# A change to a kernel

A Trainium2 kernel in Tile for eight cores. Each change is traced through the code before it is run; then its result is given, and at the end why.

## The inputs

From the reference program:

~~~python
kernel_name = 'mk_decoder_preln_d1_seqx_r4_8e9115'
~~~

The reference program's inputs, by name, type and shape, before any split over the cores:

~~~text
x: bfloat16 [2, 1024, 256]
ctx_1024: bfloat16 [2, 77, 256]
L0_attn_Wc_down: bfloat16 [256, 128]
L0_attn_Wq_up: bfloat16 [128, 256]
L0_attn_Wkv_up: bfloat16 [128, 32]
L0_attn_Wc_proj: bfloat16 [256, 256]
L0_xattn_W_qkv: bfloat16 [256, 768]
L0_xattn_b_qkv: bfloat16 [768]
L0_xattn_W_out: bfloat16 [256, 256]
L0_xattn_b_out: bfloat16 [256]
L0_ffn_gate_w: bfloat16 [14, 256]
L0_ffn_w1: bfloat16 [14, 256, 512]
L0_ffn_b1: bfloat16 [14, 512]
L0_ffn_w2: bfloat16 [14, 512, 256]
L0_ffn_b2: bfloat16 [14, 256]
~~~

## The kernel

This version passes the check below. Parts that the changes do not touch are left out, as marked.

~~~python
import numpy as np
# ... lines 2 to 13 stand in the diff
def kernel(tc, ins, outs):
    nc = tc.nc
    bf = ml_dtypes.bfloat16
    p = np.arange(128)
    mk = np.stack([np.where(p[:, None] <= 4 * np.arange(32)[None, :] + i, BIG, 0.0) for i in range(4)])
# ... lines 19 to 27 left out
    ):
        def c(shape, dt, name):
            return cst.tile(shape, dt, name=name)
        def smt():
            return ps.tile([128, 1024], F32, name="S", tag="S")
        def misc():
# ... lines 34 to 40 stand in the diff
            wcd = c([128, 2, 128], BF, "wcd")
            wqu = c([128, 256], BF, "wqu")
            wkvu = c([128, 32], BF, "wkvu")
            ident = c([128, 128], BF, "ident")
            gm = c([128, 8, 256], BF, "gm")
            cmask = c([128, 32], BF, "cmask")
            iota = c([128, 14], F32, "iota")
            xo = c([128, 2, 256], BF, "xo")
# ... lines 49 to 53 left out
            nc.sync.dma_start(out=xo[:], in_=xor_[bass.ds(i4, 1)].rearrange("o p t d -> p (o t) d"))
            nc.scalar.dma_start(out=xt[:, 0:4], in_=xr[:, 0:4])
            nc.scalar.dma_start(out=wqu[:], in_=ins["L0_attn_Wq_up"][:, :])
            wkvu_ = nc.sync.dma_start(out=wkvu[:], in_=ins["L0_attn_Wkv_up"][:, :])
            nc.sync.dma_start(out=xt[:, 4:8], in_=xr[:, 4:8])
            nc.sync.dma_start(out=cmask[:], in_=cmask_d[bass.ds(i4, 1)].rearrange("o p r -> p (o r)"))
            nc.scalar.preload_act_table_set("natural_log_exp_and_others")
            nc.gpsimd.memset(ident[:], 1.0)
            nc.gpsimd.affine_select(ident[:], ident[:], pattern=[[1, 128]], compare_op=OP.is_equal, fill=0.0,
                                    base=0, channel_multiplier=-1)
            gm8 = c([128, 8], F32, "gm8")
            nc.gpsimd.memset(gm8[:], 0.25)
            nc.gpsimd.affine_select(gm8[:], gm8[:], pattern=[[-16, 8]], compare_op=OP.is_ge, fill=0.0,
                                    base=0, channel_multiplier=1)
            nc.gpsimd.affine_select(gm8[:], gm8[:], pattern=[[16, 8]], compare_op=OP.is_ge, fill=0.0,
                                    base=15, channel_multiplier=-1)
            eps = c([128, 1], F32, "eps")
            nc.vector.memset(eps[:], 1e-5)
            ones = c([128, 256], BF, "ones")
            nc.vector.memset(ones[:], 1.0)
            zer = c([128, 272], BF, "zer")
            nc.vector.memset(zer[:], 0.0)
            for g in range(8):
                nc.vector.tensor_scalar(gm[:, g, :], ones[:], gm8[:, g:g + 1], None, op0=OP.mult)
            V = c([128, 8, 17], BF, "V")
            nc.gpsimd.memset(V[:, :, 16:17], 1.0)
            brow = c([128, 128], BF, "brow")
            nc.gpsimd.memset(brow[:], 0.0)
# ... lines 82 to 98 stand in the diff
            nc.sync.dma_start(out=brow[0:56, :], in_=ins["L0_ffn_b1"].rearrange("e (c p) -> (e c) p", p=128))
            nc.sync.dma_start(out=brow[56:60, :], in_=bq[0:512].rearrange("(c p) -> c p", p=128))
            nc.sync.dma_start(out=gw[0:14, :], in_=ins["L0_ffn_gate_w"][:, :])
            nc.sync.dma_start(out=wqkv[:], in_=ins["L0_xattn_W_qkv"].rearrange("(k p) d -> p k d", p=128))
            wcp = c([128, 2, 256], BF, "wcp")
# ... lines 104 to 110 left out
            nc.sync.dma_start(out=b2[0:14, :], in_=ins["L0_ffn_b2"][:, :])
            w1 = c([128, 14, 2, 512], BF, "w1")
            w2 = c([128, 14, 4, 256], BF, "w2")
            for e in range(0, 14, 2):
                nc.sync.dma_start(
                    out=w1[:, e:e + 2], in_=ins["L0_ffn_w1"][e:e + 2].rearrange("e (k p) f -> p e k f", p=128))
                nc.sync.dma_start(
                    out=w2[:, e:e + 2], in_=ins["L0_ffn_w2"][e:e + 2].rearrange("e (k p) d -> p e k d", p=128))
            def evac(eng, dst, src):
                if eng is nc.scalar:
# ... lines 121 to 232 stand in the diff
                pend = []
                nc.tensor.matmul(O[t][:, 0:272], zer[:, 0:128], zer[:, 0:272], start=True, stop=False, skip_group_check=True)
                def pv(j, gs):
                    for g in gs:
                        for h in (g, 8 + g):
                            nc.tensor.matmul(O[t][:, h * 17:(h + 1) * 17], PT[t, j][:, h, :], V[:, j, :],
                                             start=False, stop=(j == 4 * t + 3), skip_group_check=True)
                for j in range(4 * t + 4):
                    lo = max(0, 32 * (j - 4 * t))
                    w = 128 - lo
                    st = {128: 256, 96: 256, 64: 128, 32: 64}[w]
                    n = min(8, 1024 // st)
                    for g0 in range(0, 8, n):
# ... lines 246 to 252 stand in the diff
                            strip = PT[t, j][:].rearrange("p (c g) w -> p c g w", c=2)[:, :, g0:g0 + n, lo:lo + 32]
                            nc.vector.tensor_tensor(
                                strip, strip, cmask[:].unsqueeze(1).unsqueeze(1).to_broadcast([128, 2, n, 32]), op=OP.min)
                        for a in pend:
                            pv(*a)
                        pend = [(j, range(g0, g0 + n))]
                        yield
                for a in pend:
                    pv(*a)
# ... lines 262 to 269 stand in the diff
                nc.tensor.transpose(mb[:, 0:128], brow[:], ident[:])
# ... lines 271 to 283 stand in the diff
                for cc in range(2):
                    for k in range(2):
                        nc.tensor.matmul(m[:, cc * 77:(cc + 1) * 77], wqkv[:, k, 256 + cc * 128:256 + (cc + 1) * 128],
                                         ctxT[:, k, :], start=(k == 0), stop=(k == 1))
                for cc in range(2):
                    nc.vector.tensor_scalar(k2T[:, cc, :], m[:, cc * 77:(cc + 1) * 77], bT[:, 58 + cc:59 + cc], None, op0=OP.add)
                for cc in range(2):
                    nc.gpsimd.tensor_tensor(k2z[:, cc], k2T[:, cc, :].unsqueeze(1).to_broadcast([128, 8, 77]),
                                            gm[:, :, 0:77], op=OP.mult)
                yield
                m = misc()
                for k in range(2):
                    nc.tensor.matmul(m[0:77, 0:256], ctxT[:, k, :], wqkv[:, k, 512:768], start=(k == 0), stop=(k == 1))
# ... lines 297 to 335 stand in the diff
                for cc in range(2):
                    for k in range(2):
                        nc.tensor.matmul(m[:, cc * 128:(cc + 1) * 128], wqkv[:, k, cc * 128:(cc + 1) * 128], xT2[:, k, :],
                                         start=(k == 0), stop=(k == 1))
                for cc in range(2):
                    nc.vector.tensor_scalar(q2[:, cc, :], m[:, cc * 128:(cc + 1) * 128], bT[:, 56 + cc:57 + cc], None,
                                            op0=OP.add)
                yield
                P2 = w_([128, 16, 128], BF, "P2")
                for cc in range(2):
                    S = smt()
                    for g in range(8):
                        nc.tensor.matmul(S[0:77, g * 128:(g + 1) * 128], k2z[:, cc, g, :], q2[:, cc, :], start=True, stop=True)
                    nc.scalar.activation(P2[0:77, cc * 8:(cc + 1) * 8, :], S[0:77, :].rearrange("p (g w) -> p g w", g=8), AF.Exp)
                    yield
# ... lines 351 to 420 stand in the diff
                for _ in g:
                    k += 1
# ... lines 423 to 462 stand in the diff
            cc.remote_dma_broadcast_einops(every[:], mine[:].rearrange("p t d -> p (t d)"), remote_sem=recv, repeat="R p f -> S p R f")
            cc.wait_inc(recv, 16, acquire=[every[:]])
        ev = every[:].rearrange("p (b i) (t d) -> p b i t d", b=2, t=2)
        for b in range(2):
            for t in range(2):
                dst = out[b, t * 512:(t + 1) * 512, :].rearrange("(p i) d -> p i d", i=4)
                nc.sync.dma_start(out=dst, in_=ev[:, b, :, t, :])
~~~

## The check

Each version is built for the chip and then run in the instruction-level simulator with its race detector on. The run must end, and the outputs must be finite and agree with the reference within bounds. A version can fail by a data race, a semaphore race, a deadlock, NaN or inf, wrong values, a read of memory that it has not written, or a refusal by the build. The simulator fills memory that was never written with NaN and refuses most reads of bytes that still belong to an earlier tile. Tile gives a tile its slot at its first write; tiles of one tag take their slots in the order in which the code first writes them, while other ready work may be reordered; a deadlock over slots is found when the kernel is built.

## Change 1, to the kernel above

~~~diff
--- before.py
+++ after.py
@@ -2,12 +2,16 @@
 import ml_dtypes
 import concourse.bass as bass
 from concourse import mybir
+from concourse.dve_ops import TENSOR_ADD_SAT
 BF = mybir.dt.bfloat16
 F32 = mybir.dt.float32
 U16 = mybir.dt.uint16
 AF = mybir.ActivationFunctionType
 OP = mybir.AluOpType
 AX = mybir.AxisListType
+I32 = mybir.dt.int32
+F16 = mybir.dt.float16
+ET = mybir.EngineType
 BIG = 3.0e38
 def input_shard_spec():
     return {"x": ("core_a", None, None), "ctx_1024": ("core_a", None, None)}
@@ -34,7 +38,6 @@
             return ps.tile([128, 512], F32, name="M", tag="M")
         def w_(shape, dt, name):
             return wk.tile(shape, dt, name=name, tag=name)
-        ET = mybir.EngineType
         with tc.manual_schedule():
             xt = c([128, 8, 256], BF, "xt")
             xr = x[0].rearrange("(j p) d -> p j d", p=128)
@@ -82,17 +85,34 @@
             gw = c([128, 256], BF, "gw")
             nc.gpsimd.memset(gw[:], 0.0)
             PT = {}
-            for t in range(2):
-                for j in range(4 * t + 4):
-                    PT[t, j] = c([128, 16, 128], BF, f"PT{t}_{j}")
+            for j in range(4):
+                PT[0, j] = PT[1, 4 + j] = c([128, 16, 128], BF, f"PTd{j}")
+            PT[1, 0] = PT[1, 2] = c([128, 16, 128], BF, "PTa")
+            PT[1, 1] = PT[1, 3] = c([128, 16, 128], BF, "PTb")
             for jj in range(1, 4):
                 nc.gpsimd.memset(PT[0, jj][:, :, 0:32 * jj], 0.0)
             b2 = c([128, 256], BF, "b2")
             nc.gpsimd.memset(b2[:], 0.0)
             nc.gpsimd.iota(iota[:], pattern=[[1, 14]], base=0, channel_multiplier=0,
                            allow_small_or_imprecise_dtypes=True)
-            for jj in range(1, 4):
-                nc.gpsimd.memset(PT[1, 4 + jj][:, :, 0:32 * jj], 0.0)
+            iota5 = c([128, 512], F16, "iota5")
+            xg = c([128, 2, 768], BF, "xg")
+            yT_ = c([128, 2, 768], BF, "yT_")
+            xe = [c([128, 2, 256], BF, f"xe{i}") for i in range(4)]
+            ye = [c([128, 2, 256], BF, f"ye{i}") for i in range(2)]
+            hT = [c([128, 4, 256], BF, f"hT{i}") for i in range(2)]
+            identf = c([128, 128], F32, "identf")
+            tri = c([128, 128], BF, "tri")
+            V2 = c([128, 16, 17], BF, "V2")
+            nc.gpsimd.memset(V2[:, :, 16:17], 1.0)
+            nc.gpsimd.tensor_copy(identf[:], ident[:])
+            nc.gpsimd.memset(tri[:], 1.0)
+            nc.gpsimd.affine_select(tri[:], tri[:], pattern=[[1, 128]], compare_op=OP.is_gt, fill=0.0,
+                                    base=0, channel_multiplier=-1)
+            nc.gpsimd.iota(iota5[:], pattern=[[1, 512]], base=0, channel_multiplier=0, allow_small_or_imprecise_dtypes=True)
+            nc.gpsimd.memset(xg[:, :, 512:768], 0.0)
+            nc.gpsimd.memset(ye[0][:], 0.0)
+            nc.gpsimd.memset(ye[1][:], 0.0)
             wqkv = c([128, 2, 768], BF, "wqkv")
             ctxs = c([128, 256], BF, "ctxs")
             nc.sync.dma_start(out=ctxs[0:77, :], in_=ctx[0])
@@ -121,112 +141,186 @@
                     eng.copy(dst, src)
                 else:
                     eng.tensor_copy(dst, src)
-            def ln_stats(src):
-                st = w_([128, 6], F32, "st")
-                mv = w_([128, 2], F32, "mv")
-                nc.vector.bn_stats(st[:], src)
-                nc.vector.bn_aggr(mv[:], st[:])
-                l = w_([128, 1], F32, "lnl")
-                r = w_([128, 1], F32, "lnr")
-                nc.scalar.activation(l[:], mv[:, 1:2], AF.Ln, bias=eps[:])
-                nc.scalar.activation(r[:], l[:], AF.Exp, scale=-0.5)
-                return mv, r
-            def layer_norm(src, dst):
-                mv, r = ln_stats(src)
-                nc.vector.tensor_scalar(dst, src, mv[:, 0:1], r[:], op0=OP.subtract, op1=OP.mult)
-            def transp2(src, dst, eng):
-                m = misc()
-                mb = m[:].bitcast(BF).rearrange("p (a b) -> p a b", b=128)
+            def rstd_of(dst, var, tmp):
+                nc.scalar.activation(tmp, var, AF.Ln, bias=eps[:])
+                nc.scalar.activation(dst, tmp, AF.Exp, scale=-0.5)
+            xT = c([128, 2, 1024], BF, "xT")
+            stx = c([128, 10, 6], F32, "stx")
+            mvx = c([128, 10, 2], F32, "mvx")
+            rsx = c([128, 10], F32, "rsx")
+            lnx = c([128, 10], F32, "lnx")
+            Krep = c([128, 8, 8, 16], BF, "Krep")
+            kv_ = c([128, 8, 32], F32, "kv_")
+            KT = [c([128, 2, 128], BF, f"KT{j}") for j in range(4)]
+            qz = [c([128, 8, 2, 128], BF, f"qz{t}") for t in range(2)]
+            wsum = c([128, 1], F32, "wsum")
+            wcT = c([128, 256], BF, "wcT")
+            nmean = c([128, 1], F32, "nmean")
+            wcTc = c([128, 256], BF, "wcTc")
+            wqc = c([128, 2, 256], BF, "wqc")
+            wkv = c([128, 2, 32], BF, "wkv")
+            def kt(j):
+                return KT[j // 2][:, j % 2, :]
+            def bn(i):
+                src = xt[:, i, :] if i < 8 else xo[:, i - 8, :]
+                nc.vector.bn_stats(stx[:, i, :], src)
+            def ag(i):
+                nc.vector.bn_aggr(mvx[:, i, :], stx[:, i, :])
+            def xtr(j0):
+                m = misc()
+                mb = m[:].bitcast(BF)[:, 0:512].rearrange("p (k j b) -> p k j b", k=2, j=2)
+                for jj in range(2):
+                    for k in range(2):
+                        nc.tensor.transpose(mb[:, k, jj, :], xt[:, j0 + jj, k * 128:(k + 1) * 128], ident[:])
+                return mb
+            def xtr_evac(eng, mb, j0):
+                evac(eng, xT[:, :, j0 * 128:(j0 + 2) * 128], mb.rearrange("p k j b -> p k (j b)"))
+            def kvmm(j0, n):
+                m = misc()
+                mk_ = m[:, 0:32 * n].rearrange("p (j d) -> p j d", j=n)
+                for jj in range(n):
+                    j = j0 + jj
+                    for k in range(2):
+                        nc.tensor.matmul(mk_[:, jj, :], xT[:, k, j * 128:(j + 1) * 128], wkv[:, k, :],
+                                         start=(k == 0), stop=(k == 1))
+                return mk_
+            def krep(eng, src, j0, n):
+                for jj in range(n):
+                    j = j0 + jj
+                    eng.tensor_scalar(Krep[:, j], src[:, jj, 0:16].unsqueeze(1).to_broadcast([128, 8, 16]),
+                                      rsx[:, j:j + 1], None, op0=OP.mult)
+                eng.tensor_tensor(V[:, j0:j0 + n, 0:16], src[:, :, 16:32],
+                                  rsx[:, j0:j0 + n].unsqueeze(2).to_broadcast([128, n, 16]), op=OP.mult)
+            def krepT(j0):
+                m = misc()
+                mb = m[:].bitcast(BF)[:, 0:256].rearrange("p (j b) -> p j b", j=2)
+                for jj in range(2):
+                    nc.tensor.transpose(mb[:, jj, :], Krep[:, j0 + jj].rearrange("p g d -> p (g d)"), ident[:])
+                return mb
+            def own_tr(t):
+                m = misc()
+                mb = m[:].bitcast(BF)[:, 0:256].rearrange("p (k b) -> p k b", k=2)
+                for k in range(2):
+                    nc.tensor.transpose(mb[:, k, :], xo[:, t, k * 128:(k + 1) * 128], ident[:])
+                return mb
+            def qmm(xoT):
+                m = misc()
+                for k in range(2):
+                    nc.tensor.matmul(m[:, 0:256], xoT[:, k, :], wqc[:, k, :], start=(k == 0), stop=(k == 1))
+                return m[:, 0:256]
+            def tr2(src):
+                m = misc()
+                mb = m[:].bitcast(BF)[:, 0:256].rearrange("p (k b) -> p k b", k=2)
                 for k in range(2):
                     nc.tensor.transpose(mb[:, k, :], src[:, k * 128:(k + 1) * 128], ident[:])
-                evac(eng, dst, mb[:, 0:2, :])
+                return mb
+            def qzmul(t, qT, eng, g, n=2):
+                eng.tensor_tensor(
+                    qz[t][:, g:g + n].rearrange("p g c r -> p g (c r)"),
+                    qT[:].rearrange("p c r -> p (c r)").unsqueeze(1).to_broadcast([128, n, 256]),
+                    gm[:, g:g + n, :], op=OP.mult)
             m = misc()
             mb = m[:].bitcast(BF)
             for k in range(2):
                 nc.tensor.transpose(mb[:, k * 128:(k + 1) * 128], wcd[:, k, :], ident[:])
-            wsum = c([128, 1], F32, "wsum")
-            wcT = c([128, 256], BF, "wcT")
             nc.scalar.activation(wcT[:], mb[:, 0:256], AF.Copy, accum_out=wsum[:])
-            nmean = c([128, 1], F32, "nmean")
             nc.vector.tensor_scalar(nmean[:], wsum[:], 1.0 / 256, None, op0=OP.mult)
-            wcTc = c([128, 256], BF, "wcTc")
+            bn(0)
             nc.vector.tensor_scalar(wcTc[:], wcT[:], nmean[:], None, op0=OP.subtract)
-            wqc = c([128, 2, 256], BF, "wqc")
+            t01 = xtr(0)
             m = misc()
             for k in range(2):
-                nc.tensor.matmul(m[:, k * 256:(k + 1) * 256], wcT[:, k * 128:(k + 1) * 128], wqu[:], start=True, stop=True)
+                nc.tensor.matmul(m[:, k * 256:(k + 1) * 256], wcTc[:, k * 128:(k + 1) * 128], wqu[:], start=True, stop=True)
             nc.scalar.copy(wqc[:], m[:].rearrange("p (k d) -> p k d", k=2))
-            wkv = c([128, 2, 32], BF, "wkv")
+            bn(8)
+            xtr_evac(nc.vector, t01, 0)
             m = misc()
             for k in range(2):
                 nc.tensor.matmul(m[:, k * 32:(k + 1) * 32], wcTc[:, k * 128:(k + 1) * 128], wkvu[:], start=True, stop=True)
+            ot = own_tr(0)
             nc.vector.tensor_copy(wkv[:], m[:, 0:64].rearrange("p (k d) -> p k d", k=2))
-            qz = {}
-            def queries(t, ev):
-                xno = w_([128, 256], BF, "xno")
-                layer_norm(xo[:, t, :], xno[:])
-                yield
-                xnoT = w_([128, 2, 128], BF, "xnoT")
-                transp2(xno[:], xnoT[:], ev)
-                yield
+            ag(0)
+            ag(8)
+            xoT = w_([128, 2, 128], BF, "xoT")
+            nc.vector.tensor_copy(xoT[:], ot)
+            bn(1)
+            mk01 = kvmm(0, 2)
+            q_ps = qmm(xoT)
+            ag(1)
+            rstd_of(rsx[:, 8:9], mvx[:, 8, 1:2], lnx[:, 8:9])
+            rstd_of(rsx[:, 0:2], mvx[:, 0:2, 1], lnx[:, 0:2])
+            qn = w_([128, 256], BF, "qn")
+            nc.scalar.activation(qn[:], q_ps, AF.Copy, scale=rsx[:, 8:9])
+            krep(nc.vector, mk01, 0, 2)
+            kt_ = krepT(0)
+            qt_ = tr2(qn)
+            qT = w_([128, 2, 128], BF, "qT")
+            nc.scalar.copy(qT[:], qt_)
+            nc.vector.tensor_copy(KT[0][:], kt_)
+            qzmul(0, qT, nc.vector, 0)
+            qzmul(0, qT, nc.vector, 2)
+            qzmul(0, qT, nc.gpsimd, 6)
+            qzmul(0, qT, nc.vector, 4)
+            def kv23():
+                mb = xtr(2)
+                xtr_evac(nc.vector, mb, 2)
+                bn(2)
+                bn(3)
+                ag(2)
+                ag(3)
+                yield
+                rstd_of(rsx[:, 2:4], mvx[:, 2:4, 1], lnx[:, 2:4])
+                mk_ = kvmm(2, 2)
+                krep(nc.vector, mk_, 2, 2)
+                yield
+                mb = krepT(2)
+                nc.vector.tensor_copy(KT[1][:], mb)
+                yield
+            def q1():
+                ot = own_tr(1)
+                xoT = w_([128, 2, 128], BF, "xoT")
+                nc.vector.tensor_copy(xoT[:], ot)
+                bn(9)
+                ag(9)
+                yield
+                q_ps = qmm(xoT)
+                rstd_of(rsx[:, 9:10], mvx[:, 9, 1:2], lnx[:, 9:10])
+                qn = w_([128, 256], BF, "qn")
+                nc.vector.tensor_scalar(qn[:], q_ps, rsx[:, 9:10], None, op0=OP.mult)
+                yield
+                qt_ = tr2(qn)
                 qT = w_([128, 2, 128], BF, "qT")
-                m = misc()
-                for cc in range(2):
-                    for k in range(2):
-                        nc.tensor.matmul(m[:, cc * 128:(cc + 1) * 128], wqc[:, k, cc * 128:(cc + 1) * 128], xnoT[:, k, :],
-                                         start=(k == 0), stop=(k == 1))
-                evac(ev, qT[:], m[:, 0:256].rearrange("p (k d) -> p k d", k=2))
-                yield
-                qz[t] = c([128, 8, 2, 128], BF, f"qz{t}")
-                for g in range(0, 8, 2):
-                    nc.vector.tensor_tensor(
-                        qz[t][:, g:g + 2].rearrange("p g c r -> p g (c r)"),
-                        qT[:].rearrange("p c r -> p (c r)").unsqueeze(1).to_broadcast([128, 2, 256]),
-                        gm[:, g:g + 2, :], op=OP.mult)
-                yield
-            xT = c([128, 2, 1024], BF, "xT")
-            st8 = c([128, 8, 6], F32, "st8")
-            mv8 = c([128, 8, 2], F32, "mv8")
-            rs8 = c([128, 8], F32, "rs8")
-            ln8 = c([128, 8], F32, "ln8")
-            Krep = c([128, 8, 8, 16], BF, "Krep")
-            KT = [c([128, 128], BF, f"KT{j}") for j in range(8)]
-            def keys(h, ev):
-                m = misc()
-                mb = m[:].bitcast(BF).rearrange("p (k j b) -> p k j b", k=2, j=4)
-                for jj in range(4):
-                    for k in range(2):
-                        nc.tensor.transpose(mb[:, k, jj, :], xt[:, 4 * h + jj, k * 128:(k + 1) * 128], ident[:])
-                evac(ev, xT[:, :, h * 512:(h + 1) * 512], mb.rearrange("p k j b -> p k (j b)"))
-                yield
-                hs = slice(4 * h, 4 * h + 4)
-                for jj in range(4):
-                    j = 4 * h + jj
-                    nc.vector.bn_stats(st8[:, j, :], xt[:, j, :])
-                    nc.vector.bn_aggr(mv8[:, j, :], st8[:, j, :])
-                nc.scalar.activation(ln8[:, hs], mv8[:, hs, 1], AF.Ln, bias=eps[:])
-                nc.scalar.activation(rs8[:, hs], ln8[:, hs], AF.Exp, scale=-0.5)
-                yield
-                m = misc()
-                mk_ = m[:, 0:128].rearrange("p (j d) -> p j d", j=4)
-                for jj in range(4):
-                    j = 4 * h + jj
-                    for k in range(2):
-                        nc.tensor.matmul(mk_[:, jj, :], xT[:, k, j * 128:(j + 1) * 128], wkv[:, k, :],
-                                         start=(k == 0), stop=(k == 1))
-                for jj in range(4):
-                    j = 4 * h + jj
-                    nc.vector.tensor_scalar(Krep[:, j], mk_[:, jj, 0:16].unsqueeze(1).to_broadcast([128, 8, 16]),
-                                            rs8[:, j:j + 1], None, op0=OP.mult)
-                nc.vector.tensor_tensor(V[:, hs, 0:16], mk_[:, :, 16:32],
-                                        rs8[:, hs].unsqueeze(2).to_broadcast([128, 4, 16]), op=OP.mult)
-                yield
-                m = misc()
-                mb = m[:].bitcast(BF).rearrange("p (j b) -> p j b", j=8)
-                for jj in range(4):
-                    nc.tensor.transpose(mb[:, jj, :], Krep[:, 4 * h + jj].rearrange("p g d -> p (g d)"), ident[:])
-                for jj in range(4):
-                    evac(ev, KT[4 * h + jj][:], mb[:, jj, :])
+                nc.vector.tensor_copy(qT[:], qt_)
+                for g in (0, 2):
+                    qzmul(1, qT, nc.vector, g)
+                for g in (4, 6):
+                    qzmul(1, qT, nc.gpsimd, g)
+                yield
+            def kv47():
+                mb = xtr(4)
+                xtr_evac(nc.vector, mb, 4)
+                bn(4)
+                bn(5)
+                yield
+                mb = xtr(6)
+                xtr_evac(nc.vector, mb, 6)
+                bn(6)
+                bn(7)
+                yield
+                for j in range(4, 8):
+                    ag(j)
+                mk_ = kvmm(4, 4)
+                nc.vector.tensor_copy(kv_[:, 4:8], mk_)
+                yield
+                rstd_of(rsx[:, 4:8], mvx[:, 4:8, 1], lnx[:, 4:8])
+                krep(nc.gpsimd, kv_[:, 4:8], 4, 4)
+                yield
+                yield
+                mb = krepT(4)
+                nc.vector.tensor_copy(KT[2][:], mb)
+                yield
+                mb = krepT(6)
+                nc.vector.tensor_copy(KT[3][:], mb)
                 yield
             O = [po.tile([128, 512], F32, name=f"O{t}") for t in range(2)]
             def attn(t):
@@ -246,7 +340,7 @@
                         S = smt()
                         Sv = S[:, 0:n * st].rearrange("p (g s) -> p g s", g=n)[:, :, 0:2 * w]
                         for q in range(n):
-                            nc.tensor.matmul(Sv[:, q, :], KT[j][:], qz[t][:, g0 + q, :, lo:128], start=True, stop=True)
+                            nc.tensor.matmul(Sv[:, q, :], kt(j), qz[t][:, g0 + q, :, lo:128], start=True, stop=True)
                         dst = PT[t, j][:].rearrange("p (c g) w -> p g c w", c=2)[:, g0:g0 + n, :, lo:128]
                         nc.scalar.activation(dst, Sv.rearrange("p g (c w) -> p g c w", c=2), AF.Exp)
                         if j >= 4 * t:
@@ -262,8 +356,7 @@
                 yield
             bT = c([128, 60], F32, "bT")
             k2z = c([128, 2, 8, 77], BF, "k2z")
-            V2 = c([128, 16, 17], BF, "V2")
-            gT = c([128, 2, 14], BF, "gT")
+            gT = c([128, 2, 14], F32, "gT")
             def xprep():
                 m = misc()
                 mb = m[:].bitcast(BF)
@@ -271,13 +364,9 @@
                 for k in range(2):
                     nc.tensor.transpose(mb[:, 128 + k * 128:128 + k * 128 + 77], ctxs[0:77, k * 128:(k + 1) * 128],
                                         ident[0:77, 0:77])
-                for k in range(2):
-                    nc.tensor.transpose(mb[:, 384 + k * 128:384 + (k + 1) * 128], gw[:, k * 128:(k + 1) * 128], ident[:])
                 nc.vector.tensor_copy(bT[:], mb[:, 0:60])
                 ctxT = c([128, 2, 77], BF, "ctxT")
                 nc.vector.tensor_copy(ctxT[:], mb[:, 128:384].rearrange("p (k b) -> p k b", k=2)[:, :, 0:77])
-                nc.vector.tensor_copy(gT[:], mb[:, 384:640].rearrange("p (k b) -> p k b", k=2)[:, :, 0:14])
-                nc.gpsimd.memset(V2[:, :, 16:17], 1.0)
                 yield
                 k2T = c([128, 2, 77], BF, "k2T")
                 m = misc()
@@ -297,39 +386,66 @@
                 nc.vector.tensor_tensor(V2[0:77, :, 0:16], m[0:77, 0:256].rearrange("p (h d) -> p h d", h=16),
                                         bvb[0:77].rearrange("p (h d) -> p h d", h=16), op=OP.add)
                 yield
+                gsum = c([128, 1], F32, "gsum")
+                nc.vector.reduce_sum(gsum[:], gw[:], axis=AX.X)
+                gmn = c([128, 1], F32, "gmn")
+                nc.vector.tensor_scalar(gmn[:], gsum[:], 1.0 / 256, None, op0=OP.mult)
+                gwc = c([128, 256], F32, "gwc")
+                nc.vector.tensor_scalar(gwc[:], gw[:], gmn[:], None, op0=OP.subtract)
+                yield
+                m = misc()
+                for k in range(2):
+                    nc.tensor.transpose(m[:, k * 128:(k + 1) * 128], gwc[:, k * 128:(k + 1) * 128], identf[:])
+                nc.vector.tensor_copy(gT[:], m[:, 0:256].rearrange("p (k b) -> p k b", k=2)[:, :, 0:14])
+                yield
             x1 = c([128, 2, 256], F32, "x1")
             x2 = c([128, 2, 256], F32, "x2")
             x1b = c([128, 2, 256], F32, "x1b")
-            xnT = c([128, 2, 256], BF, "xnT")
-            acc = c([128, 2, 256], F32, "acc")
-            wgt = c([128, 2, 128], F32, "wgt")
-            wgb = c([128, 2, 128], BF, "wgb")
-            nc.gpsimd.memset(wgb[:], 0.0)
+            hh = c([128, 2, 256], F32, "hh")
+            hb = c([128, 2, 256], F32, "hb")
+            xnb = c([128, 2, 256], BF, "xnb")
+            rzs = c([128, 4, 16], F32, "rzs")
+            OH = c([128, 2, 2, 14], BF, "OH")
+            GT = c([128, 2, 2, 14], BF, "GT")
+            fi = c([128, 2, 2], F32, "fi")
+            wts = c([128, 2, 2], F32, "wts")
             mine = c([128, 2, 256], BF, "mine")
-            def chain(t):
-                def normalize(Oap):
+            P = O[0][:, 384:440]
+            def ln_rstd(src, name):
+                st = w_([128, 6], F32, "st")
+                mv = w_([128, 2], F32, "mv")
+                nc.vector.bn_stats(st[:], src)
+                nc.vector.bn_aggr(mv[:], st[:])
+                return mv
+            def chain(t, ev):
+                def normalize(Oap, idx):
                     Ov = Oap.rearrange("p (h d) -> p h d", h=16)
-                    rz = w_([128, 16], F32, "rz")
-                    nc.vector.reciprocal(rz[:], Ov[:, :, 16])
+                    rz = rzs[:, idx, :]
+                    nc.vector.reciprocal(rz, Ov[:, :, 16])
                     y = w_([128, 16, 16], BF, "y")
-                    nc.vector.tensor_tensor(y[:], Ov[:, :, 0:16], rz[:].unsqueeze(2).to_broadcast([128, 16, 16]), op=OP.mult)
+                    nc.vector.tensor_tensor(y[:], Ov[:, :, 0:16], rz.unsqueeze(2).to_broadcast([128, 16, 16]), op=OP.mult)
                     return y
-                y = normalize(O[t][:, 0:272])
-                yield
+                y = normalize(O[t][:, 0:272], t)
+                yield
+                mb = tr2(y[:].rearrange("p h d -> p (h d)"))
                 yT = w_([128, 2, 128], BF, "yT")
-                transp2(y[:].rearrange("p h d -> p (h d)"), yT[:], nc.vector)
+                evac(ev, yT[:], mb)
                 yield
                 m = misc()
                 for k in range(2):
                     nc.tensor.matmul(m[:, 0:256], yT[:, k, :], wcp[:, k, :], start=(k == 0), stop=(k == 1))
                 nc.vector.tensor_tensor(x1[:, t], m[:, 0:256], xo[:, t], op=OP.add)
                 nc.gpsimd.tensor_tensor(x1b[:, t], x1[:, t], bob[:], op=OP.add)
-                yield
+                mv = ln_rstd(x1[:, t], "a")
+                yield
+                r = w_([128, 2], F32, "r")
+                rstd_of(r[:, 0:1], mv[:, 1:2], r[:, 1:2])
                 xn = w_([128, 256], BF, "xn")
-                layer_norm(x1[:, t], xn[:])
-                yield
+                nc.vector.tensor_scalar(xn[:], x1[:, t], mv[:, 0:1], r[:, 0:1], op0=OP.subtract, op1=OP.mult)
+                yield
+                mb = tr2(xn)
                 xT2 = w_([128, 2, 128], BF, "xT2")
-                transp2(xn[:], xT2[:], nc.vector)
+                evac(ev, xT2[:], mb)
                 yield
                 q2 = w_([128, 2, 128], BF, "q2")
                 m = misc()
@@ -351,70 +467,69 @@
                 m = misc()
                 for h in range(16):
                     nc.tensor.matmul(m[:, h * 17:(h + 1) * 17], P2[0:77, h, :], V2[0:77, h, :], start=True, stop=True)
-                y = normalize(m[:, 0:272])
-                yield
+                y = normalize(m[:, 0:272], 2 + t)
+                yield
+                mb = tr2(y[:].rearrange("p h d -> p (h d)"))
                 yT = w_([128, 2, 128], BF, "yT")
-                transp2(y[:].rearrange("p h d -> p (h d)"), yT[:], nc.vector)
+                evac(ev, yT[:], mb)
                 yield
                 m = misc()
                 for k in range(2):
                     nc.tensor.matmul(m[:, 0:256], yT[:, k, :], wout[:, k, :], start=(k == 0), stop=(k == 1))
                 nc.vector.tensor_tensor(x2[:, t], m[:, 0:256], x1b[:, t], op=OP.add)
                 yield
-                layer_norm(x2[:, t], acc[:, t])
-                yield
-                xh = w_([128, 256], BF, "xh")
-                nc.vector.tensor_copy(xh[:], acc[:, t])
-                xl = w_([128, 256], BF, "xl")
-                nc.vector.tensor_tensor(xl[:], acc[:, t], xh[:], op=OP.subtract)
-                transp2(xh[:], xnT[:, :, t * 128:(t + 1) * 128], nc.vector)
-                xlT = w_([128, 2, 128], BF, "xlT")
-                transp2(xl[:], xlT[:], nc.vector)
-                yield
-                m = misc()
-                for k in range(2):
-                    nc.tensor.matmul(m[:, 0:14], xnT[:, k, t * 128:(t + 1) * 128], gT[:, k, :], start=(k == 0), stop=False)
-                for k in range(2):
-                    nc.tensor.matmul(m[:, 0:14], xlT[:, k, :], gT[:, k, :], start=False, stop=(k == 1))
+                m = misc()
+                for k in range(2):
+                    nc.tensor.transpose(m[:, k * 128:(k + 1) * 128], x2[:, t, k * 128:(k + 1) * 128], identf[:])
+                x2T = w_([128, 256], F32, "x2T")
+                evac(ev, x2T[:], m[:, 0:256])
+                mv = ln_rstd(x2[:, t], "b")
+                yield
+                m = misc()
+                for k in range(2):
+                    nc.tensor.matmul(m[:, 0:14], x2T[:, k * 128:(k + 1) * 128], gT[:, k, :], start=(k == 0), stop=(k == 1))
                 lg = w_([128, 14], F32, "lg")
                 nc.vector.tensor_copy(lg[:], m[:, 0:14])
+                r = w_([128, 2], F32, "r2")
+                rstd_of(r[:, 0:1], mv[:, 1:2], r[:, 1:2])
                 yield
                 m8 = w_([128, 8], F32, "m8")
                 i8 = w_([128, 8], U16, "i8")
                 nc.vector.max(m8[:], lg[:])
                 nc.vector.max_index(i8[:], m8[:], lg[:])
-                fi = w_([128, 2], F32, "fi")
-                nc.vector.tensor_copy(fi[:], i8[:, 0:2])
+                nc.vector.tensor_copy(fi[:, t, :], i8[:, 0:2])
+                io = iota[:].unsqueeze(1).to_broadcast([128, 2, 14])
+                fb = fi[:, t, :].unsqueeze(2).to_broadcast([128, 2, 14])
+                nc.vector.tensor_tensor(OH[:, t], io, fb, op=OP.is_equal)
+                nc.vector.tensor_tensor(GT[:, t], io, fb, op=OP.is_gt)
+                yield
+                if t == 0:
+                    nc.tensor.matmul(P[:, 0:56], zer[:, 0:128], zer[:, 0:56], start=True, stop=False, skip_group_check=True)
+                for k in range(2):
+                    nc.tensor.matmul(P[:, 14 * t:14 * t + 14], tri[:], OH[:, t, k, :], start=False, stop=False, skip_group_check=True)
+                    nc.tensor.matmul(P[:, 42:56], ones[:, 0:128], OH[:, t, k, :], start=False, stop=(t == 1), skip_group_check=True)
+                    if t == 0:
+                        nc.tensor.matmul(P[:, 14:28], ones[:, 0:128], OH[:, t, k, :], start=False, stop=False, skip_group_check=True)
+                    nc.tensor.matmul(P[:, 0:42], ones[:, 0:128], GT[:, t, k, :].unsqueeze(1).to_broadcast([128, 3, 14]),
+                                     start=False, stop=(t == 1), skip_group_check=True)
+                yield
+                nc.vector.tensor_scalar(xnb[:, t], x2[:, t], mv[:, 0:1], r[:, 0:1], op0=OP.subtract, op1=OP.mult)
                 nm = w_([128, 1], F32, "nm")
-                nc.vector.tensor_scalar(nm[:], m8[:, 0:1], -1.0, None, op0=OP.mult)
+                nc.vector.tensor_scalar(nm[:], m8[:, 0:1], r[:, 0:1], -1.0, op0=OP.mult, op1=OP.mult)
+                yield
                 ee = w_([128, 14], F32, "ee")
                 zz = w_([128, 1], F32, "zz")
-                nc.scalar.activation(ee[:], lg[:], AF.Exp, bias=nm[:], accum_out=zz[:])
-                o0 = w_([128, 14], F32, "o0")
-                nc.vector.tensor_scalar(o0[:], iota[:], fi[:, 0:1], None, op0=OP.is_equal)
-                o1 = w_([128, 14], F32, "o1")
-                nc.vector.scalar_tensor_tensor(o1[:], iota[:], fi[:, 1:2], o0[:], op0=OP.is_equal, op1=OP.add)
-                yield
-                pm = w_([128, 14], F32, "pm")
-                nc.vector.tensor_tensor(pm[:], ee[:], o1[:], op=OP.mult)
-                sm = w_([128, 1], F32, "sm")
-                nc.vector.reduce_sum(sm[:], pm[:], axis=AX.X)
+                e2 = w_([128, 2], F32, "e2")
+                s2 = w_([128, 1], F32, "s2")
+                nc.scalar.activation(ee[:], lg[:], AF.Exp, bias=nm[:], scale=r[:, 0:1], accum_out=zz[:])
+                nc.scalar.activation(e2[:], m8[:, 0:2], AF.Exp, bias=nm[:], scale=r[:, 0:1], accum_out=s2[:])
+                yield
+                nc.gpsimd.tensor_scalar(hh[:, t], x2[:, t], mv[:, 0:1], r[:, 0:1], op0=OP.subtract, op1=OP.mult)
                 dn = w_([128, 1], F32, "dn")
-                nc.vector.tensor_scalar(dn[:], zz[:], 1e-10, sm[:], op0=OP.mult, op1=OP.max)
+                nc.vector.tensor_scalar(dn[:], zz[:], 1e-10, s2[:], op0=OP.mult, op1=OP.max)
                 rd = w_([128, 1], F32, "rd")
                 nc.vector.reciprocal(rd[:], dn[:])
-                nc.vector.tensor_scalar(wgt[:, t, 0:14], pm[:], rd[:], None, op0=OP.mult)
-                nc.vector.tensor_copy(wgb[:, t, 0:14], wgt[:, t, 0:14])
-                yield
-                wT = w_([128, 128], BF, "wT")
-                m = misc()
-                mb = m[:].bitcast(BF)
-                nc.tensor.transpose(mb[:, 0:128], wgb[:, t, :], ident[:])
-                nc.vector.tensor_copy(wT[:], mb[:, 0:128])
-                yield
-                m = misc()
-                nc.tensor.matmul(m[:, 0:256], wT[:], b2[:], start=True, stop=True)
-                nc.vector.tensor_tensor(acc[:, t], acc[:, t], m[:, 0:256], op=OP.add)
+                nc.vector.tensor_scalar(wts[:, t, :], e2[:], rd[:], None, op0=OP.mult)
                 yield
             def run(g, n=None):
                 k = 0
@@ -423,40 +538,171 @@
                     if n is not None and k >= n:
                         return True
                 return False
-            def weave(a, b, na=1, nb=1):
-                la = lb = True
-                while la or lb:
-                    if la:
-                        la = run(a, na)
-                    if lb:
-                        lb = run(b, nb)
+            def weave(*gs):
+                live = [[g, n] for g, n in gs]
+                while live:
+                    live = [[g, n] for g, n in live if run(g, n)]
             def seq(*gs):
                 for g in gs:
                     yield from g
-            weave(keys(0, nc.scalar), queries(0, nc.scalar))
-            weave(attn(0), seq(queries(1, nc.vector), keys(1, nc.vector), xprep()), 1, 2)
-            weave(attn(1), chain(0), 1, 1)
-            run(chain(1))
-            for e in range(14):
+            def delay(k, g):
+                for _ in range(k):
+                    yield
+                yield from g
+            a0 = attn(0)
+            run(a0, 1)
+            weave((seq(kv23(), q1()), 1), (a0, 1))
+            ch0 = chain(0, nc.vector)
+            oth = seq(kv47(), xprep())
+            a1 = attn(1)
+            more = True
+            while more:
+                more = run(a1, 1)
+                run(oth, 1)
+                run(ch0, 1)
+            run(oth)
+            ch1 = chain(1, nc.scalar)
+            weave((ch1, 1), (ch0, 1))
+            cn = c([1, 2, 14], I32, "cn")
+            nc.vector.tensor_scalar(cn[:, 0, :], P[0:1, 42:56], 1.0, None, op0=OP.max)
+            prod = c([128, 2, 2, 14], F32, "prod")
+            nc.vector.tensor_tensor(prod[:], OH[:], P[:, 0:28].rearrange("p (t e) -> p t e", t=2).unsqueeze(2).to_broadcast([128, 2, 2, 14]), op=OP.mult)
+            nc.vector.tensor_copy(cn[:, 1, :], P[0:1, 28:42])
+            sl = c([128, 4], F32, "sl")
+            nc.vector.reduce_sum(sl[:], prod[:].rearrange("p t c e -> p (t c) e"), axis=AX.X)
+            Sm = c([128, 4, 512], BF, "Sm")
+            for q in range(4):
+                nc.vector.tensor_scalar(Sm[:, q, :], iota5[:], sl[:, q:q + 1], None, op0=OP.is_equal)
+            why = "a core has 256 tokens, so a count is at most 256 and an offset at most 512"
+            def load(eng_t, row, e0, e1, mx):
+                _, v = nc.values_load_multi_w_load_instructions(
+                    cn[:, row, e0:e1], engines=[eng_t], min_val=1 - row, max_val=mx, skip_runtime_bounds_check_because=why)
+                return list(v)
+            peN = [nc.tensor.shape_register(i) for i in range(14)]
+            peB = [nc.tensor.shape_register(14 + i) for i in range(14)]
+            acH = [nc.scalar.shape_register(i) for i in range(14)]
+            acY = [nc.scalar.shape_register(14 + i) for i in range(14)]
+            NP, NA, FD = [], [], []
+            def regs_pe(e0, e1):
+                NP.extend(load(ET.PE, 0, e0, e1, 256))
+                for e in range(e0, e1):
+                    nc.tensor.move_shape([peN[e], peB[e]], [[(1, NP[e])], [(0, NP[e])]])
+            def regs_act(e0, e1):
+                NA.extend(load(ET.Activation, 0, e0, e1, 256))
+                for e in range(e0, e1):
+                    nc.scalar.move_shape([acH[e], acY[e]], [[(1, NA[e]), (256, 4)], [(1, NA[e]), (256, 2)]])
+            def regs_dve(e0, e1):
+                FD.extend(load(ET.DVE, 1, e0, e1, 512))
+            xgp = smt()
+            for q in range(4):
+                for dc in range(2):
+                    nc.tensor.matmul(xgp[:, dc * 512:(dc + 1) * 512], xnb[:, q // 2, dc * 128:(dc + 1) * 128], Sm[:, q, :],
+                                     start=(q == 0), stop=(q == 3))
+            regs_pe(0, 4)
+            nc.scalar.copy(xg[:, 0, 0:512], xgp[:, 0:512])
+            nc.vector.tensor_copy(xg[:, 1, 0:512], xgp[:, 512:1024])
+            regs_act(0, 4)
+            regs_dve(0, 4)
+            hs, yes = {}, {}
+            def st0(e):
+                nc.vector.tensor_copy(xe[e % 4][:], xg[:, :, bass.ds(FD[e], 256)])
+            def st1(e):
                 S = smt()
                 for fc in range(4):
+                    o = S[:, fc * 256:(fc + 1) * 256].shape_from_register(peN[e])
                     for k in range(2):
-                        nc.tensor.matmul(S[:, fc * 256:(fc + 1) * 256], w1[:, e, k, fc * 128:(fc + 1) * 128], xnT[:, k, :],
-                                         start=(k == 0), stop=(k == 1))
-                hT = w_([128, 4, 256], BF, "hT")
-                for fc in range(4):
-                    nc.scalar.activation(hT[:, fc, :], S[:, fc * 256:(fc + 1) * 256], AF.Gelu, bias=bT[:, e * 4 + fc:e * 4 + fc + 1])
-                m = misc()
+                        nc.tensor.matmul(o, w1[:, e, k, fc * 128:(fc + 1) * 128], xe[e % 4][:, k, :].shape_from_register(peN[e]),
+                                         start=(k == 0), stop=False)
+                    nc.tensor.matmul(o, brow[:], ident[:, 4 * e + fc:4 * e + fc + 1].to_broadcast([128, 256]).shape_from_register(peB[e]),
+                                     start=False, stop=True)
+                nc.scalar.activation(hT[e % 2][:].shape_from_register(acH[e]),
+                                     S[:].rearrange("p (c n) -> p c n", c=4).shape_from_register(acH[e]), AF.Gelu)
+            def st2(e):
+                m = misc()
+                mv_ = m[:].rearrange("p (c n) -> p c n", c=2)
+                for dc in range(2):
+                    o = mv_[:, dc, :].shape_from_register(peN[e])
+                    for fc in range(4):
+                        nc.tensor.matmul(o, w2[:, e, fc, dc * 128:(dc + 1) * 128], hT[e % 2][:, fc, :].shape_from_register(peN[e]),
+                                         start=(fc == 0), stop=(fc == 3))
+                nc.scalar.activation(ye[e % 2][:].shape_from_register(acY[e]), mv_.shape_from_register(acY[e]), AF.Copy)
+            def st3(e):
+                nc.vector.tensor_copy(yT_[:, :, bass.ds(FD[e], 256)], ye[e % 2][:])
+            G = c([128, 2, 512], BF, "G")
+            Ga = c([128, 2, 512], BF, "Ga")
+            wTs = c([128, 2, 128], BF, "wTs")
+            wgb = c([128, 2, 128], BF, "wgb")
+            GTs = c([128, 2, 4, 128], BF, "GTs")
+            wpr = c([128, 2, 2, 14], F32, "wpr")
+            def side():
                 for t in range(2):
-                    for fc in range(4):
-                        nc.tensor.matmul(m[:, t * 256:(t + 1) * 256], hT[:, fc, t * 128:(t + 1) * 128], w2[:, e, fc, :],
-                                         start=(fc == 0), stop=(fc == 3))
+                    nc.vector.tensor_scalar(Ga[:, t], Sm[:, 2 * t], wts[:, t, 0:1], None, op0=OP.mult)
+                    nc.vector.scalar_tensor_tensor(G[:, t], Sm[:, 2 * t + 1], wts[:, t, 1:2], Ga[:, t], op0=OP.mult, op1=OP.add)
+                    yield
+                    m = misc()
+                    mb = m[:].bitcast(BF)[:, 0:512].rearrange("p (c b) -> p c b", c=4)
+                    for q in range(4):
+                        nc.tensor.transpose(mb[:, q, :], G[:, t, q * 128:(q + 1) * 128], ident[:])
+                    nc.vector.tensor_copy(GTs[:, t], mb)
+                    yield
+                nc.gpsimd.memset(wgb[:], 0.0)
+                nc.gpsimd.tensor_tensor(wpr[:], OH[:], wts[:].unsqueeze(3).to_broadcast([128, 2, 2, 14]), op=OP.mult)
+                nc.gpsimd.tensor_tensor(wgb[:, :, 0:14], wpr[:, :, 0], wpr[:, :, 1], op=OP.add)
+                yield
+                m = misc()
+                mb = m[:].bitcast(BF)[:, 0:256].rearrange("p (c b) -> p c b", c=2)
                 for t in range(2):
-                    nc.vector.scalar_tensor_tensor(acc[:, t], m[:, t * 256:(t + 1) * 256], wgt[:, t, e:e + 1], acc[:, t],
-                                                   op0=OP.mult, op1=OP.add)
+                    nc.tensor.transpose(mb[:, t, :], wgb[:, t, :], ident[:])
+                nc.vector.tensor_copy(wTs[:], mb)
+                yield
+                m = misc()
+                for t in range(2):
+                    nc.tensor.matmul(m[:, t * 256:(t + 1) * 256], wTs[:, t, :], b2[:], start=True, stop=True)
+                nc.vector.tensor_tensor(hb[:], m[:].rearrange("p (t d) -> p t d", t=2), hh[:], op=OP.add)
+                yield
+            sd = side()
+            st0(0)
+            st0(1)
+            st0(2)
+            st1(0)
+            regs_dve(4, 8)
+            regs_act(4, 8)
+            regs_pe(4, 8)
+            for e in range(14):
+                if e == 2:
+                    regs_dve(8, 12)
+                    regs_act(8, 12)
+                    regs_pe(8, 12)
+                if e == 4:
+                    regs_dve(12, 14)
+                    regs_act(12, 14)
+                    regs_pe(12, 14)
+                if e + 3 < 14:
+                    st0(e + 3)
+                if e < 13:
+                    st1(e + 1)
+                st2(e)
+                if e >= 1:
+                    st3(e - 1)
+                if e >= 4:
+                    run(sd, 1)
+            run(sd)
+            st3(13)
+            S = smt()
+            sb = S[:].bitcast(BF)[:, 0:1024].rearrange("p (q d) -> p q d", q=4)
+            for q in range(4):
+                for dc in range(2):
+                    nc.tensor.transpose(sb[:, q, dc * 128:(dc + 1) * 128], yT_[:, dc, q * 128:(q + 1) * 128], ident[:])
+            yn = c([128, 4, 256], BF, "yn")
+            nc.scalar.copy(yn[:, 0:2], sb[:, 0:2])
+            nc.vector.tensor_copy(yn[:, 2:4], sb[:, 2:4])
+            res = c([128, 2, 256], F32, "res")
             for t in range(2):
-                nc.vector.tensor_scalar(acc[:, t], acc[:, t], 100.0, -100.0, op0=OP.min, op1=OP.max)
-                nc.vector.tensor_tensor(mine[:, t], acc[:, t], x2[:, t], op=OP.add)
+                m = misc()
+                for q in range(4):
+                    nc.tensor.matmul(m[:, 0:256], GTs[:, t, q, :], yn[:, q, :], start=(q == 0), stop=(q == 3))
+                nc.vector.custom_op(TENSOR_ADD_SAT, out=res[:, t], in0=m[:, 0:256], in1=hb[:, t], s0=100.0, s1=-100.0)
+                nc.vector.tensor_tensor(mine[:, t], res[:, t], x2[:, t], op=OP.add)
         every = c([128, 8, 512], BF, "every")
         with tc.collective(replica_groups=[list(range(8))], shared_outs=[every[:]], sems=1) as cc:
             (recv,) = cc.sems
~~~

### Trace

1. Hunks in order, without judgement.
- Imports: adds `TENSOR_ADD_SAT`, `I32`, `F16`, `ET`.
- PT buffers: `PT[1, 4+j]` now shares `PT[0, j]`; `PT[1,0]` and `PT[1,2]` share PTa; `PT[1,1]` and `PT[1,3]` share PTb. The memsets for t=1 go.
- New constants: `iota5`, `xg`, `yT_`, `xe`, `ye`, `hT`, `identf`, `tri`; `V2` moves earlier.
- Prologue: the layer-norm helpers become `bn`, `ag`, `rstd_of`, `kvmm`, `krep`, `krepT`, `own_tr`, `qmm`; the generators become `kv23`, `q1`, `kv47`. Pool tag M is used throughout.
- `attn`: `KT[j]` becomes `kt(j)`, now in pairs.
- `xprep`: the gate transpose moves to F32 at the end; the V2 memset moves earlier.
- `chain`: new rstd form, F32 router, counts in `P = O[0][:, 384:440]`.
- Driver: `weave` takes pairs, `delay` is added, and attention, `oth` and `ch0` step together.
- Expert loop: counts go to registers, with dynamic shapes and gather/scatter by matmul.

2. PT sharing. Could the new exps overwrite probabilities not yet consumed? For t=1, j=0..5 each have two strips of n=4; j=6 and j=7 have one each. The exp for j=2 g0=0 is issued when `pend` is (1, 4..7). The last `pv(0, ...)` was issued in the step for j=1 g0=0, so PTa has been read in program order and the tile history gives the WAR edge. `PT[0, jj]` has columns 0:32*jj zeroed, and t=1, j=4+jj has `lo` = 32*jj, so the same columns stay zero. This closes on `lo = max(0, 32 * (j - 4 * t))`.

3. Prologue use of tag M. The most tiles live at once is two: `t01` with the wqc tile; the wkv tile with `ot`; `mk01` with `q_ps`; `kt_` with `qt_`. The number of slots is on a line left out, but two suffice: the wkv tile follows `xtr_evac(nc.vector, t01, 0)`, `own_tr(0)` follows the scalar copy of wqc, and each evacuation waits only for earlier work. No cycle appears with two slots.

4. First weave. `run(a0, 1)` does j=0, g 0..3, needing `KT[0]`, `qz[0]` and V for later; these are written above it. Then the weave alternates: kv23 step 1, a0 step 2; kv23 step 2, a0 step 3 (j=1); kv23 step 3 writes `KT[1]`, a0 step 4; q1 step 1, a0 step 5 (j=2). `kt(2)` is `KT[1][:, 0]`, written one turn earlier. `weave` ends only when both generators are exhausted, so `qz[1]` is written before `a1`. Closed.

5. Main loop, the three generators by hand:
`more = run(a1, 1)` / `run(oth, 1)` / `run(ch0, 1)`.
`run(g, 1)` advances one yield. Here `oth = seq(kv47(), xprep())` and `ch0 = chain(0, nc.vector)`.
- kv47 yields: 1 after bn(5); 2 after bn(7); 3 after the `kv_` copy; 4 after `krep`; 5 the bare second `yield`; 6 after `KT[2]`; 7 after `KT[3]`.
- xprep therefore starts in trip 8.
For a1, j=4 comes at trip 9 and j=6 at trip 13. `KT[2]` is written in trip 6 and `KT[3]` in trip 7, so attention is served.

6. Does `ch0` find what xprep prepares? Its yields:
- trip 1: `normalize(O[t]...)`; trip 2: yT; trip 3: x1 and mv; trip 4: xn; trip 5: xT2;
- trip 6: q2, with `nc.vector.tensor_scalar(q2[:, cc, :], ..., bT[:, 56 + cc:57 + cc], ...)`;
- trips 7 and 8: scores from `k2z[:, cc, g, :]`;
- trip 9: `nc.tensor.matmul(..., P2[0:77, h, :], V2[0:77, h, :])`.
The writers in xprep:
- trip 8: `nc.vector.tensor_copy(bT[:], mb[:, 0:60])`, before its first yield;
- trip 9: k2T and k2z;
- trip 10: `V2[0:77, :, 0:16]`.
So bT is read in trip 6 and first written in trip 8; k2z is read in trip 7 and first written in trip 9.

7. Is there another writer? `bT = c([128, 60], F32, "bT")` and `k2z = c(...)` are made just before xprep, with no memset beside them, so left-out earlier lines cannot write those tiles. Between their creation and the main loop no other printed line writes either. V2 has only its column 16 set by the early memset. In the kernel before, `weave(attn(0), seq(queries(1, nc.vector), keys(1, nc.vector), xprep()), 1, 2)` ran xprep to its end before `weave(attn(1), chain(0), 1, 1)`. That order has gone. `delay` would shift a generator, but no printed line calls it.

8. Could scheduling put the write ahead of the read? Dependencies follow program order: the read in trip 6 has no earlier write to depend on, and the copy in trip 8 becomes a WAR after it. Both are on VectorE, which the Trainium skill's ScalarE/VectorE queue note describes as strict FIFO. The code also sits inside `tc.manual_schedule()`. The suspicion stands: the read at q2 takes bytes of a tile not yet written, on every schedule.

9. Remaining places, briefly. The matmul `P[:, 0:56]` with `start=True` clears the written-bits of the whole O[0] bank, as the Trainium skill's PSUM page says of `first_mm`. O[0] columns 0:272 were last accumulated in attn(0) and read in trip 1, while this matmul is in ch0's trip 15, so nothing is lost. After the `while` loop ch0 has made 16 steps, so t=0's P work precedes that of ch1. gT is written in oth trip 12 and read in ch0 trip 13.

10. Expert loop. `st0` copies 256 columns from `FD[e]`, at most 512, so up to 768, the width of xg; columns 512:768 are zeroed. `yT_` is written at increasing offsets, each store 256 wide; with 512 slots in total the union covers 0:512, since the last non-empty segment runs to 512. `ye` is zeroed first, so its unwritten tail is finite. No earlier failure arises here, and it comes after step 6 in any case.

11. Weighing. The certain fault is met first at q2 of `chain(0)`: bT is read two trips before its only write, followed by k2z and V2 in the same manner. It does not depend on timing. It could also show as NaN or as a slot problem in the build, but its direct form is a read of a never-written tile. The forecast is a failure of that kind.

Verdict before the run: it reads memory that it has not written, or goes out of bounds (chance of passing: 4 in 100).

### Result

The version read memory that it had not written, or went out of bounds.

~~~text
concourse.bass_interp.WorkerFailure: Worker process crashed during simulation: 1 (exit code 1), 2 (exit code 1), 3 (exit code 1), 4 (exit code 1), 5 (exit code 1), 6 (exit code 1), 7 (exit code 1), 8 (exit code 1)
Worker 1 raised RuntimeError: Attempt to read data for sbuf tensor bT_301 (id: 73) accessed memory that's uninitialized
(The other workers' errors are in this exception's `raised`, and on stderr.)
~~~

## Trying a fix

Steps 5 and 6 found this fault. The message's `bT_301` is the tile `bT`, which q2 of `chain(0)` reads in trip 6, while `xprep` first writes it in trip 8. `k2z` lags by two trips and `V2` by one. `oth` must therefore start two steps ahead; `ch0` keeps its place against `ch1`.

~~~diff
--- before.py
+++ after.py
@@ -556,4 +556,5 @@
             oth = seq(kv47(), xprep())
             a1 = attn(1)
+            run(oth, 2)
             more = True
             while more:
~~~

With two steps of `oth` done before the loop, `bT` is written in trip 6, `k2z` in trip 7, `V2` in trip 8 and `gT` in trip 10. `oth` runs before `ch0` in each trip, and the reads come in trips 6, 7, 9 and 13. The advanced steps finish with their M tiles before yielding, and no tile is added. A fault in the routing or expert part, hidden so far, is the main risk. Chance of passing: 85 in 100.

The patched version passed the check.

The run confirms that two early steps of `oth` are enough for `bT`, `k2z` and `V2`, and that the routing and expert code passes; the patched version was not run on a chip. The patch cures the fault. Its cost is that `xtr(4)`, `xtr(6)` and their copies now precede `attn(1)` instead of being stepped between its strips. Wrapping `chain(0, nc.vector)` in the printed `delay` with a count of 2 would by the same count also put the writes first; that form was not run.

## Why change 1 failed

The rule comes from the check: a version can fail by a read of memory that it has not written, and this read of `bT` on VectorE is refused. Tile's ordering cannot help, because it makes the later copy wait for the earlier read. Before the change, `xprep` ran to its end inside the `attn(0)` weave, so its tiles were filled before `chain(0)` began.

A chip would be harmed (not run): by the code's order q2 would take whatever the SBUF bytes held, and VectorE's strict FIFO, from the Trainium skill, keeps the copy behind the read.

The trace in hindsight. The forecast before the first run was right. Steps 5 and 6 decided it by counting the yields of both generators, and the recount agrees; step 7 holds too.

The failing run stopped before it could show the later reads that step 6 named, of `k2z` and `V2`. The patched version has neither fault, since each tile is now written no later than its reader's trip, and `oth` runs ahead of `ch0` within a trip.

Step 3 could not read the slot count of tag M, which is on a left-out line. The failing run reached the simulator, so the build had found no deadlock over slots, as step 3 expected. It did not settle steps 9 and 10; the patched version keeps those lines and passed.

To carry over. To carry over: when a change replaces a generator that ran to its end with one stepped beside its consumer, count the yields of both and check that the writes of all the bytes a read takes are issued before that read, also within one trip of the loop; a first write to one column of a tile, as in `V2`, is not enough.
